# A change to a kernel

A Trainium2 kernel in raw Bass. Each change is traced through the code before it is run; then its result is given, and at the end why.

## The inputs

From the reference program:

~~~python
kernel_name = 'mk_gnn_resnorm_d2_gnn_r32_d3fb3a'
~~~

The reference program's inputs, by name, type and shape:

~~~text
x: float32 [3125, 128]
src: int32 [103125]
dst: int32 [103125]
edge_attr_64: float32 [103125, 64]
edge_weight: float32 [103125]
L1_gnn_W_node: float32 [128, 128]
L1_gnn_W_edge: float32 [128, 64]
L1_gnn_a: float32 [4, 96]
~~~

## The kernel

This version passes the check below. Parts that the changes do not touch are left out, as marked.

~~~python
from contextlib import ExitStack
import numpy as np
import concourse.bass as bass
from concourse import mybir
F32, BF16, I32 = mybir.dt.float32, mybir.dt.bfloat16, mybir.dt.int32
ALU, ACT = mybir.AluOpType, mybir.ActivationFunctionType
AX = mybir.AxisListType
P = 128
N, D, E, DE = 3125, 128, 103125, 64
H, HD = 4, 32
NB = -(-N // P)
NL = N - (NB - 1) * P
NP = NB * P
NT = -(-E // P)
EL = E - (NT - 1) * P
TR = 7
RW = TR * P
RF, RL = divmod(E, RW)
RR = RF + 1
TP = RR * TR
BT = 2 * NB + 1
BTP = BT + 1
HT = BTP // 2
SLOTS = P * NB * BT
REC = 8
SG = 62
SH = SG // 2
NG = NT // SG
assert NG * SG == NT and RR <= P and BT == 51 and HT == 26
LAYERS = 3
EPS = 1e-5
BANK = 512
BPB = BANK // P
RING = 5
assert NB % RING == 0
def banks_of(n):
    return [list(range(s, min(s + BPB, n))) for s in range(0, n, BPB)]
def build(nc, x, src, dst, edge_attr, edge_weight, w_node, w_edge, att, out):
    ctx = ExitStack()
    slots = nc.dram_tensor("slots", (SLOTS + P, REC), F32, kind="Internal").ap()
    adj = nc.dram_tensor("adj", (NB, P, NP), F32, kind="Internal").ap()
    with ctx:
        def sb(name, shape, dt, c=ctx):
            return c.enter_context(nc.sbuf_tensor(name, shape, dt))
        def sem(name):
            return ctx.enter_context(nc.semaphore(name))
        ident = sb("ident", [P, P], F32)
        identb = sb("identb", [P, P], BF16)
        ones = sb("ones", [P, P], F32)
# ... lines 50 to 54 left out
        acc = sb("acc", [P, NB, D], F32)
        rec = sb("rec", [P, TP, REC], F32)
        slot_i = sb("slot_i", [P, TP], I32)
        st_rec = sb("st_rec", [P, 2, SH, REC], F32)
        st_slot = sb("st_slot", [P, 2, SH], I32)
        acat = sb("acat", [P, 3, H], F32)
        wn = sb("wn", [P, D], F32)
        we2 = sb("we2", [P, 2, DE], F32)
        wext = sb("wext", [P, D + 2 * H], F32)
        wedge = sb("wedge", [P, 2 * H], F32)
        with ExitStack() as c:
            src_i, dst_i, w_r = sb("src_i", [P, RW], I32, c), sb("dst_i", [P, RW], I32, c), sb("w_r", [P, RW], F32, c)
            ti = sb("ti", [P, 2, RW], I32, c)
            srcb, dstb = sb("srcb", [P, RW], F32, c), sb("dstb", [P, RW], F32, c)
            src1, dst1 = sb("src1", [P, RW], F32, c), sb("dst1", [P, RW], F32, c)
            same = sb("same", [P, RW], F32, c)
            tmp = sb("tmp", [P, 4, RW], F32, c)
            rank = sb("rank", [P, RW], F32, c)
            lasts = sb("lasts", [P, NB], F32, c)
# ... lines 74 to 94 left out
        with ExitStack() as c:
# ... lines 96 to 109 left out
            msp = sb("msp", [P, 3, H], BF16, c)
            emn = sb("emn", [P, H], F32, c)
            me = sb("me", [P, BTP, H], F32, c)
            ex = sb("ex", [P, BTP, H + 1], F32, c)
            msg = sb("msg", [P, 2, BPB, D], F32, c)
            hsp = sb("hsp", [P, NB, 3, D + 2 * H], BF16, c)
        st = sb("st", [P, 4, NB], F32)
        hx = ablk[:, 0:2, :].rearrange("p r n -> p (r n)")[:, 0:NB * (D + 2 * H)].rearrange("p (b n) -> p b n", b=NB)
        bank = [ctx.enter_context(nc.psum_tensor(f"bank{i}", [P, BANK], F32)) for i in range(8)]
        names = """consts clears ld_idx ld_w ld_x zeroed ea0 ea1 first_ready base_ready ahead_bc
            ahead_ready base_ps wt_ps wt_sb eaT_ps eaT_sb se_ps se_free rec_se place_ready place_ps place_sb
            place_free rec_ready staged armed half0 half1 landed need_ready edge_done
            r3a r3b r3_free0 r3_free1 oh_ready oh_used0 row_ps row_free row_sb diag_ps row_add adj_out
            a0 a1 a2 a3 a4 a_used0 a_used1 a_used2 a_used3 a_used4 stage_sb stage_free lay_ps lay_sb lay_T cur_sb
            x1_ready x1T_ps x1T_sb h_ps h_sb h_split
            r6_in r6_free s6_ready tr_ps tr_sb at_ps at_sb atT_ps z_sb zT_ps zs_sb v_ps m_sb emn_sb mg_ps arg_sb ex_sb
            hg_ps msg_sb msg_used num_free y_sb outs rs_var rs_std""".split()
        s = {n: sem(n) for n in names}
        e_rows = lambda t: t[0:RF * RW].rearrange("(r w) -> r w", w=RW)
# ... lines 129 to 131 left out
        def _(sp):
# ... lines 133 to 136 left out
            for h in range(H):
                sp.dma_start(acat[h * HD:(h + 1) * HD, :, h], att[h, :].rearrange("(k d) -> d k", k=3),
                             allow_slow_non_contiguous=True).then_inc(s["ld_w"], 16)
            sp.dma_start(wn[:, :], w_node).then_inc(s["ld_w"], 16)
            for k in range(2):
                sp.dma_start(we2[:, k, :], w_edge).then_inc(s["ld_w"], 16)
            def load_attr(g, buf, tiles=SH, last=0):
                view = edge_attr[bass.ds(g * (SG * P), SG * P), :] if not last else None
                if view is not None:
                    view = view.rearrange("(k u p) d -> k p u d", k=2, p=P)
                    for k in range(2):
                        sp.dma_start(ea[:, buf, :, k, :], view[k]).then_inc(s[f"ea{buf}"], 16)
                else:
                    e0 = g * SG * P
                    sp.dma_start(ea[:, buf, :, 0, :], edge_attr[e0:e0 + SH * P, :].rearrange("(u p) d -> p u d", p=P))\
                        .then_inc(s[f"ea{buf}"], 16)
                    e0 += SH * P
                    sp.dma_start(ea[:, buf, 0:SH - 1, 1, :],
                                 edge_attr[e0:e0 + (SH - 1) * P, :].rearrange("(u p) d -> p u d", p=P))\
                        .then_inc(s[f"ea{buf}"], 16)
                    e0 += (SH - 1) * P
                    sp.dma_start(ea[0:EL, buf, SH - 1, 1, :], edge_attr[e0:E, :]).then_inc(s[f"ea{buf}"], 16)
            load_attr(0, 0)
            load_attr(1, 1)
# ... lines 161 to 165 left out
            sp.dma_start(xs[0:NL, NB - 1, :], x[(NB - 1) * P:N, :]).then_inc(s["ld_x"], 16)
            sp.dma_start(slots[0:SLOTS, :].rearrange("(p j t) f -> p j (t f)", p=P, j=NB),
                         zrec[:, :].rearrange("p (o n) -> p o n", o=1).broadcast_to([P, NB, BT * REC]))\
                .then_inc(s["zeroed"], 16)
            sp.dma_start(slots[SLOTS:SLOTS + P, :], zrec[:, 0:REC]).then_inc(s["zeroed"], 16)
            with sp.Fori(1, NG // 2) as g2:
                for buf in range(2):
                    sp.wait_ge(s["eaT_ps"], (g2 * 2 + (buf - 1)) * -(-SH // BPB))
                    load_attr(g2 * 2 + buf, buf)
            sp.wait_ge(s["eaT_ps"], (NG - 2) * -(-SH // BPB))
            load_attr(NG - 1, 0, last=1)
            sp.wait_ge(s["landed"], 2 * NG + 2)
            sp.wait_ge(s["edge_done"], 2)
            all_slots = slots[0:SLOTS, :].rearrange("(p t) f -> p (t f)", p=P)
            with sp.Fori(0, NB) as j:
                for c in range(2):
                    sp.wait_ge(s[f"r3_free{c}"], j)
                    n = HT if c == 0 else HT - 1
                    sp.dma_start(r3[:, c, 0:n, :].rearrange("p t f -> p (t f)"),
                                 all_slots[:, bass.ds(j * (BT * REC) + c * HT * REC, n * REC)])\
                        .then_inc(s["r3a" if c == 0 else "r3b"], 16)
            sp.wait_ge(s["adj_out"], 16 * NB)
            with sp.Fori(0, LAYERS * NB // RING) as r:
                for u in range(RING):
                    sp.wait_ge(s[f"a_used{u}"], r)
                    sp.dma_start(ablk[:, u, :], adj[bass.ds((r % (NB // RING)) * RING + u, 1), :, :]
                                 .rearrange("o p n -> (o p) n")).then_inc(s[f"a{u}"], 16)
            sp.wait_ge(s["h_split"], 1)
            with sp.Fori(0, NB) as j:
                sp.wait_ge(s["r6_free"], j)
                sp.dma_start(r6[:, 0:BT, :].rearrange("p t f -> p (t f)"),
                             all_slots[:, bass.ds(j * (BT * REC), BT * REC)]).then_inc(s["r6_in"], 16)
            sp.wait_ge(s["y_sb"], 1)
            sp.dma_start(out[0:(NB - 1) * P, :].rearrange("(b p) d -> p b d", p=P), cur[:, 0:NB - 1, :])\
                .then_inc(s["outs"], 16)
            sp.dma_start(out[(NB - 1) * P:N, :], cur[0:NL, NB - 1, :]).then_inc(s["outs"], 16)
            sp.wait_ge(s["outs"], 32)
        @block.gpsimd
        def _(pool):
            pool.memset(src_i[:, :], -1).then_inc(s["clears"], 1)
            pool.memset(dst_i[:, :], NP - 1).then_inc(s["clears"], 1)
            pool.memset(acat[:, :, :], 0.0).then_inc(s["clears"], 1)
            pool.memset(zrec[:, :], 0.0).then_inc(s["clears"], 1)
            c = s["consts"]
            pool.memset(w_r[:, :], 0.0).then_inc(c, 1)
            pool.memset(ident[:, :], 0.0).then_inc(c, 1)
            pool.memset(identb[:, :], 0.0).then_inc(c, 1)
            pool.memset(ones[:, :], 1.0).then_inc(c, 1)
            pool.memset(upper[:, :], 1.0).then_inc(c, 1)
            pool.memset(xs[:, NB - 1, :], 0.0).then_inc(c, 1)
            pool.memset(trash[:, 1:2], 1.0).then_inc(c, 1)
            pool.memset(zerob[:, :], 0.0).then_inc(c, 1)
            pool.memset(rec[:, :, 3:4], 0.0).then_inc(c, 1)
            pool.wait_ge(c, 9)
            pool.affine_select(out=ident[:, :], in_=ident[:, :], compare_op=ALU.not_equal, fill=1.0, base=0,
                               pattern=[[-1, P]], channel_multiplier=1).then_inc(c, 1)
            pool.affine_select(out=identb[:, :], in_=identb[:, :], compare_op=ALU.not_equal, fill=1.0, base=0,
                               pattern=[[-1, P]], channel_multiplier=1).then_inc(c, 1)
            pool.affine_select(out=upper[:, :], in_=upper[:, :], compare_op=ALU.is_ge, fill=0.0, base=-1,
                               pattern=[[1, P]], channel_multiplier=-1).then_inc(c, 1)
            pool.affine_select(out=trash[:, 1:2], in_=trash[:, 1:2], compare_op=ALU.is_ge, fill=0.0, base=EL - 1,
                               pattern=[[0, 1]], channel_multiplier=-1).then_inc(c, 1)
            pool.iota(trash[:, 0:1], pattern=[[0, 1]], base=SLOTS, channel_multiplier=1,
                      allow_small_or_imprecise_dtypes=True).then_inc(c, 1)
            pool.iota(iota_n[:, :], pattern=[[1, P]], base=1, channel_multiplier=0,
                      allow_small_or_imprecise_dtypes=True).then_inc(c, 1)
            pool.iota(iota_nt[:, :, :], pattern=[[1, P], [0, BTP]], base=1, channel_multiplier=0,
                      allow_small_or_imprecise_dtypes=True).then_inc(c, 1)
            pool.wait_ge(s["zeroed"], 32)
            pool.wait_ge(s["rec_ready"], 1)
            pool.wait_ge(s["rec_se"], NG)
            with pool.Fori(0, NG) as g:
                for k in range(2):
                    half = s[f"half{k}"]
                    pool.wait_ge(half, g * (16 * SH))
                    pool.sem_inc(s["landed"], 1)
                    pool.tensor_copy(st_rec[:, k, :, :], rec[:, bass.ds(g * SG + k * SH, SH), :]).then_inc(s["staged"], 1)
                    pool.tensor_copy(st_slot[:, k, :], slot_i[:, bass.ds(g * SG + k * SH, SH)]).then_inc(s["staged"], 1)
                    pool.wait_ge(s["staged"], g * 4 + (2 * k + 2))
                    pool.sem_inc(s["armed"], 1)
                    for u in range(SH):
                        pool.indirect_dma_start(
                            out=slots, out_offset=bass.IndirectOffsetOnAxis(ap=st_slot[:, k, u:u + 1], axis=0),
                            in_=st_rec[:, k, u, :], in_offset=None).then_inc(half, 16)
            for k in range(2):
                pool.wait_ge(s[f"half{k}"], NG * 16 * SH)
                pool.sem_inc(s["landed"], 1)
        @block.tensor
        def _(pe):
            pe.wait_ge(s["consts"], 16)
            pe.wait_ge(s["ld_w"], 16 * (H + 3))
            pe.transpose(bank[0][:, 0:D], wn[:, :], ident[:, :])
            pe.matmul(bank[1][:, 0:2 * H], wn[:, :], acat[:, 0:2, :].rearrange("p k h -> p (k h)"),
                      start=True, stop=True)
            pe.matmul(bank[2][:, 0:H], we2[:, :, :].rearrange("p k d -> p (k d)"), acat[:, 2, :],
                      start=True, stop=True).then_inc(s["wt_ps"], 1)
            pe.wait_ge(s["first_ready"], 1)
            pe.matmul(bank[3][:, 0:P], ones[:, :], diag[:, :], start=True, stop=True).then_inc(s["ahead_bc"], 1)
            pe.wait_ge(s["ahead_ready"], 1)
            pe.matmul(bank[4][:, 0:NB], ahead[:, :], lasts[:, :], start=True, stop=True).then_inc(s["base_ps"], 1)
            pe.wait_ge(s["wt_sb"], 1)
            chunks = [list(range(u, min(u + BPB, SH))) for u in range(0, SH, BPB)]
            NC = len(chunks)
            def group(g, buf, load_count):
                pe.wait_ge(s[f"ea{buf}"], load_count)
                for ci in range(NC + 1):
                    if ci < NC:
                        r = ci % 2
                        pe.wait_ge(s["eaT_sb"], g * NC + (ci - 1) if ci else g * NC - 0)
                        for k, u in enumerate(chunks[ci]):
                            m = pe.transpose(bank[5 + r][:, k * P:(k + 1) * P],
                                             ea[:, buf, u, :, :].rearrange("p k d -> p (k d)"), ident[:, :])
                        m.then_inc(s["eaT_ps"], 1)
                    if ci >= 1:
                        if ci == 1:
                            pe.wait_ge(s["rec_se"], g)
                        pe.wait_ge(s["eaT_sb"], g * NC + ci)
                        for k, u in enumerate(chunks[ci - 1]):
                            m = pe.matmul(bank[7][:, u * 2 * H:(u + 1) * 2 * H],
                                          eaT[:, (ci - 1) % 2, k * P:(k + 1) * P], wedge[:, :], start=True, stop=True)
                m.then_inc(s["se_ps"], 1)
            with pe.Fori(0, NG // 2) as g2:
                for buf in range(2):
                    group(g2 * 2 + buf, buf, (g2 + 1) * 32)
            group(NG - 1, 0, NG // 2 * 32 + 48)
            pe.wait_ge(s["place_ready"], 1)
            for n in range(4 * TR):
                f, b = n // TR, n % TR
                if n >= 2:
                    pe.wait_ge(s["place_sb"], n - 1)
                a = (rank, w_r, src1, dst1)[f]
                pe.transpose(bank[n % 2][:, 0:P], a[:, b * P:(b + 1) * P], ident[:, :]).then_inc(s["place_ps"], 1)
            groups = banks_of(NB)
            with pe.Fori(0, NB) as j:
                for i in range(NB):
                    if i % BPB == 0:
                        pe.wait_ge(s["row_free"], j * len(groups) + i // BPB)
                    n = 0
                    for t in (2 * i, 2 * i + 1):
                        c, u = divmod(t, HT)
                        if u == 0:
                            pe.wait_ge(s["oh_ready"], j * 2 + (c + 1))
                        for k in range(3):
                            m = pe.matmul(bank[i // BPB][:, i % BPB * P:(i % BPB + 1) * P], oh_d[:, c, :, u],
                                          oh_w[:, c, k, :, u], start=(n == 0), stop=(n == 5))
                            n += 1
                    if i == groups[i // BPB][-1]:
                        m.then_inc(s["row_ps"], 1)
                    elif 2 * i + 1 == HT - 1:
                        m.then_inc(s["oh_used0"], 1)
                pe.wait_ge(s["row_add"], j)
                for k in range(3):
                    m = pe.matmul(bank[7][:, 0:P], oh_d[:, 1, :, BT - 1 - HT], oh_w[:, 1, k, :, BT - 1 - HT],
                                  start=(k == 0), stop=(k == 2))
                m.then_inc(s["diag_ps"], 1)
            with pe.Fori(0, LAYERS) as l:
                pe.wait_ge(s["row_sb"], NB * len(groups))
                pe.wait_ge(s["cur_sb"], l * len(groups) + 1)
                for g, bs in enumerate(groups):
                    pe.matmul(bank[g][:, 0:len(bs) * P], zerob[:, 0:P], zerob[:, 0:len(bs) * P], start=True, stop=False)
                with pe.Fori(0, NB // RING) as r:
                    for u in range(RING):
                        pe.wait_ge(s[f"a{u}"], (l * (NB // RING) + r + 1) * 16)
                        pe.wait_ge(s["stage_sb"], l * NB + r * RING + (u + 1))
                        for g, bs in enumerate(groups):
                            w = len(bs) * P
                            m = pe.matmul(bank[g][:, 0:w], stage[:, u, :], ablk[:, u, g * BANK:g * BANK + w],
                                          start=False, stop=False)
                        m.then_inc(s[f"a_used{u}"], 1)
                for g, bs in enumerate(groups):
                    m = pe.matmul(bank[g][:, 0:len(bs) * P], zerob[:, 0:P], zerob[:, 0:len(bs) * P], start=False, stop=True)
                    m.then_inc(s["lay_ps"], 1)
                for g, bs in enumerate(groups):
                    pe.wait_ge(s["lay_sb"], l * len(groups) + (g + 1))
                    for k, b in enumerate(bs):
                        m = pe.transpose(bank[g][:, k * P:(k + 1) * P], curT[:, b * P:(b + 1) * P], ident[:, :])
# ... lines 342 to 347 left out
            W = D + 2 * H
            for b in range(NB):
                g, k = divmod(b, 3)
                if k == 0:
                    pe.wait_ge(s["x1T_sb"], len(groups))
                    if g >= 8:
                        pe.wait_ge(s["h_sb"], g - 7)
                m = pe.matmul(bank[g % 8][:, k * W:(k + 1) * W], curT[:, b * P:(b + 1) * P], wext[:, :],
                              start=True, stop=True)
                if k == 2 or b == NB - 1:
                    m.then_inc(s["h_ps"], 1)
            pe.wait_ge(s["h_split"], 1)
            NQ = BTP // BPB
            with pe.Fori(0, NB) as j:
                pe.wait_ge(s["num_free"], j)
                pe.wait_ge(s["s6_ready"], j + 1)
                for n in range(2 * NQ):
                    q, k = divmod(n, 2)
                    if n >= 4:
                        pe.wait_ge(s["tr_sb"], j * (2 * NQ) + (n - 3))
                    for v in range(BPB):
                        t = BPB * q + v
                        if k == 0:
                            m = pe.transpose(bank[n % 4][:, v * P:(v + 1) * P], d6[:, t, :], ident[:, :])
                        else:
                            m = pe.transpose(bank[n % 4][:, 0:BANK // 2].bitcast(BF16)[:, v * P:(v + 1) * P],
                                             s6[:, :, t], identb[:, :])
                    m.then_inc(s["tr_ps"], 1)
                for t in range(BT):
                    if t % BPB == 0:
                        pe.wait_ge(s["tr_sb"], j * (2 * NQ) + (2 * (t // BPB) + 2))
                    o = bank[4 + t // 40][:, t % 40 * 3 * H:(t % 40 + 1) * 3 * H]
                    hs = hsp[:, t // 2, :, :] if t < BT - 1 else hsp[:, bass.ds(j, 1), :, :].rearrange("p o k n -> p (o k) n")
# ... lines 381 to 404 left out
                for q in range(NQ + 1):
# ... lines 406 to 416 left out
                    if q >= 1:
                        pe.wait_ge(s["msg_sb"], j * NQ + q)
                        for v in range(BPB):
                            t = BPB * (q - 1) + v
                            if t < BT:
                                pe.matmul(bank[5][:, 0:D], d6[:, t, :], msg[:, (q - 1) % 2, v, :],
                                          start=(t == 0), stop=(t == BT - 1))
                                m = pe.matmul(bank[6][:, 0:H + 1], d6[:, t, :], ex[:, t, :],
                                              start=(t == 0), stop=(t == BT - 1))
                        m.then_inc(s["msg_used"], 1)
        @block.scalar
        def _(act):
            act.wait_ge(s["wt_ps"], 1)
            act.copy(wext[:, 0:D], bank[0][:, 0:D])
            act.copy(wext[:, D:D + 2 * H], bank[1][:, 0:2 * H])
            act.mul(wedge[:, :], ones[:, 0:2 * H], 0.0)
            act.drain()
            act.copy(wedge[0:DE, 0:H], bank[2][0:DE, 0:H])
            act.copy(wedge[DE:2 * DE, H:2 * H], bank[2][DE:2 * DE, 0:H])
            act.drain()
            act.nop().then_inc(s["wt_sb"], 1)
            NC = -(-SH // BPB)
            def group(g):
                for ci in range(NC):
                    act.wait_ge(s["eaT_ps"], g * NC + (ci + 1))
                    w = (min(SH, BPB * (ci + 1)) - BPB * ci) * P
                    act.copy(eaT[:, ci % 2, 0:w], bank[5 + ci % 2][:, 0:w]).then_inc(s["eaT_sb"], 1)
                act.wait_ge(s["se_ps"], g + 1)
                act.copy(rec[:, bass.ds(g * SG, SG), H:2 * H].rearrange("p (k u) f -> p u k f", k=2),
                         bank[7][:, 0:SH * 2 * H].rearrange("p (u k f) -> p u k f", k=2, f=H)).then_inc(s["rec_se"], 1)
            with act.Fori(0, NG // 2) as g2:
                for b in range(2):
                    group(g2 * 2 + b)
            group(NG - 1)
            act.nop().then_inc(s["edge_done"], 1)
            groups = banks_of(NB)
            with act.Fori(0, NB) as j:
                act.wait_ge(s["adj_out"], j * 16)
                for g, bs in enumerate(groups):
                    act.wait_ge(s["row_ps"], j * len(groups) + (g + 1))
                    act.copy(arow[:, g * BANK:g * BANK + len(bs) * P], bank[g][:, 0:len(bs) * P])
                    act.drain()
                    act.nop().then_inc(s["row_free"], 1)
                    act.nop().then_inc(s["row_sb"], 1)
                act.wait_ge(s["row_add"], j + 1)
                act.dma_start(adj[bass.ds(j, 1), :, :].rearrange("o p n -> (o p) n"), arow[:, :])\
                    .then_inc(s["adj_out"], 16)
            with act.Fori(0, LAYERS) as l:
                act.wait_ge(s["cur_sb"], l * len(groups) + 1)
                with act.Fori(0, NB // RING) as r:
                    for u in range(RING):
                        act.wait_ge(s[f"a_used{u}"], l * (NB // RING) + r)
                        act.copy(stage[:, u, :], cur[:, bass.ds(r * RING + u, 1), :].rearrange("p o n -> p (o n)"))\
                            .then_inc(s["stage_sb"], 1)
                for g, bs in enumerate(groups):
                    act.wait_ge(s["lay_ps"], l * len(groups) + (g + 1))
                    act.copy(curT[:, g * BANK:g * BANK + len(bs) * P], bank[g][:, 0:len(bs) * P]).then_inc(s["lay_sb"], 1)
            act.wait_ge(s["rs_var"], 1)
            act.activation(st[:, 2, :], st[:, 1, :], ACT.Sqrt).then_inc(s["rs_std"], 1)
            for g, bs in enumerate(groups):
                act.wait_ge(s["x1T_ps"], g + 1)
                act.copy(curT[:, g * BANK:g * BANK + len(bs) * P], bank[g][:, 0:len(bs) * P]).then_inc(s["x1T_sb"], 1)
            W = D + 2 * H
            for g in range(-(-NB // 3)):
                n = min(NB, 3 * g + 3) - 3 * g
                act.wait_ge(s["h_ps"], g + 1)
                act.copy(hx[:, 3 * g:3 * g + n, :].rearrange("p b n -> p (b n)"), bank[g % 8][:, 0:n * W]).then_inc(s["h_sb"], 1)
            act.wait_ge(s["h_split"], 1)
            NQ = BTP // BPB
            with act.Fori(0, NB) as j:
                act.wait_ge(s["num_free"], j)
                for n in range(2 * NQ):
                    q, k = divmod(n, 2)
                    act.wait_ge(s["tr_ps"], j * (2 * NQ) + (n + 1))
                    if k == 0:
                        act.copy(dT[:, BPB * q:BPB * (q + 1), :].rearrange("p t n -> p (t n)"), bank[n % 4][:, :])\
                            .then_inc(s["tr_sb"], 1)
                    else:
                        act.copy(sT[:, BPB * q:BPB * (q + 1), :].rearrange("p t n -> p (t n)"),
                                 bank[n % 4][:, 0:BANK // 2].bitcast(BF16)).then_inc(s["tr_sb"], 1)
                act.wait_ge(s["m_sb"], j + 1)
# ... lines 498 to 500 left out
            act.wait_ge(s["rs_var"], 2)
            act.activation(st[:, 2, :], st[:, 1, :], ACT.Sqrt).then_inc(s["rs_std"], 1)
        @block.vector
        def _(dve):
            def norm(dest, a, part):
                mean, var, std = st[:, 0, :], st[:, 1, :], st[:, 2, :]
                wide = lambda v: v.rearrange("p (b o) -> p b o", o=1).broadcast_to([P, NB, D])
# ... lines 508 to 516 left out
                dve.drain()
                dve.tensor_scalar(var, var, 1.0 / D, EPS, ALU.mult, ALU.add)
                dve.drain()
                dve.nop().then_inc(s["rs_var"], 1)
                dve.wait_ge(s["rs_std"], part)
                dve.reciprocal(st[:, 3, :], std)
                dve.drain()
                dve.tensor_tensor(dest, a, wide(st[:, 3, :]), ALU.mult)
                dve.drain()
            dve.wait_ge(s["ld_idx"], 64)
            dve.wait_ge(s["consts"], 16)
            dve.tensor_single_scalar(ti[:, 0, :], dst_i[:, :], 7, op=ALU.arith_shift_right)
            dve.tensor_single_scalar(ti[:, 1, :], src_i[:, :], 7, op=ALU.arith_shift_right)
            dve.drain()
            dve.tensor_copy(dstb[:, :], ti[:, 0, :])
            dve.tensor_copy(srcb[:, :], ti[:, 1, :])
            dve.drain()
            dve.tensor_scalar(diag[:, :], ident[:, :], dstb[:, 0:1], None, ALU.mult)
            dve.drain()
            dve.nop().then_inc(s["first_ready"], 1)
            dve.tensor_single_scalar(ti[:, 0, :], dst_i[:, :], P - 1, op=ALU.bitwise_and)
            dve.tensor_single_scalar(ti[:, 1, :], src_i[:, :], P - 1, op=ALU.bitwise_and)
# ... lines 539 to 554 left out
            dve.drain()
            dve.nop().then_inc(s["ahead_ready"], 1)
            dve.wait_ge(s["base_ps"], 1)
            dve.tensor_copy(base[:, :], bank[4][:, 0:NB])
# ... lines 559 to 592 left out
            dve.drain()
            dve.nop().then_inc(s["place_ready"], 1)
            for n in range(4 * TR):
                f, b = n // TR, n % TR
# ... lines 597 to 599 left out
            dve.drain()
            dve.tensor_copy(fix[:, 0:1], slot_i[:, NT - 1:NT])
            dve.drain()
            dve.tensor_tensor(fix[:, 1:2], fix[:, 0:1], trash[:, 0:1], ALU.subtract)
            dve.drain()
            dve.tensor_tensor(fix[:, 0:1], fix[:, 1:2], trash[:, 1:2], ALU.mult)
            dve.drain()
            dve.tensor_tensor(slot_i[:, NT - 1:NT], fix[:, 0:1], trash[:, 0:1], ALU.add)
            dve.drain()
            dve.nop().then_inc(s["rec_ready"], 1)
            dve.nop().then_inc(s["edge_done"], 1)
            dve.wait_ge(s["edge_done"], 2)
            dve.memset(r3[:, 1, HT - 1:HT, :], 0.0)
            iota_h = iota_nt[:, :, 0:HT]
            tall = lambda a: a.rearrange("p (o t) -> p o t", o=1).broadcast_to([P, P, HT])
            def one_hots(j, c):
                dve.wait_ge(s["r3a" if c == 0 else "r3b"], j * 16 + 16)
                r = r3[:, c, :, :]
                dve.tensor_copy(loc[:, c, 0, :], r[:, :, 1])
# ... lines 619 to 622 left out
                dve.drain()
                dve.nop().then_inc(s[f"r3_free{c}"], 1)
                dve.tensor_copy(wsp[:, c, 1, :], wres[:, c, 0, :])
                dve.drain()
                dve.tensor_tensor(wres[:, c, 1, :], wres[:, c, 0, :], wsp[:, c, 1, :], ALU.subtract)
                dve.drain()
                dve.tensor_copy(wsp[:, c, 2, :], wres[:, c, 1, :])
                dve.wait_ge(s["oh_used0" if c == 0 else "diag_ps"], j)
                dve.tensor_tensor(oh_s[:, c, :, :], iota_h, tall(loc[:, c, 0, :]), ALU.is_equal)
                dve.tensor_tensor(oh_d[:, c, :, :], iota_h, tall(loc[:, c, 1, :]), ALU.is_equal)
# ... lines 633 to 635 left out
                dve.drain()
                dve.nop().then_inc(s["oh_ready"], 1)
            def add_diagonal(j):
                dve.wait_ge(s["row_sb"], (j + 1) * len(banks_of(NB)))
                dve.wait_ge(s["diag_ps"], j + 1)
                a = arow[:, bass.ds(j * P, P)]
                dve.tensor_tensor(a, a, bank[7][:, 0:P], ALU.add)
                dve.drain()
                dve.nop().then_inc(s["row_add"], 1)
            one_hots(0, 0)
            one_hots(0, 1)
# ... lines 647 to 652 left out
            NGR = len(groups)
            dve.tensor_copy(cur[:, :, :], xs[:, :, :])
            dve.tensor_scalar(acc[:, :, :], xs[:, :, :], 2.0, None, ALU.mult)
            dve.drain()
            dve.nop().then_inc(s["cur_sb"], 1)
            for l in range(LAYERS):
                for g, bs in enumerate(groups):
# ... lines 660 to 664 left out
                    dve.drain()
                    dve.nop().then_inc(s["cur_sb"], 1)
            norm(cur[:, :, :], acc[:, :, :], 1)
            dve.nop().then_inc(s["x1_ready"], 1)
            dve.wait_ge(s["h_sb"], -(-NB // 3))
            for k in range(3):
# ... lines 671 to 680 left out
            dve.drain()
            dve.nop().then_inc(s["h_split"], 1)
            NQ = BTP // BPB
            RH = HT * H
            with dve.Fori(0, NB) as j:
# ... lines 686 to 693 left out
                dve.drain()
                dve.nop().then_inc(s["s6_ready"], 1)
                dve.wait_ge(s["at_ps"], j + 1)
                for lo, hi, b in ((0, 40, 4), (40, BT, 5)):
# ... lines 698 to 701 left out
                dve.drain()
                dve.nop().then_inc(s["r6_free"], 1)
                dve.scalar_tensor_tensor(out=sc[:, 0:BT, :], in0=sc2[:, 0:BT, :], scalar=0.2, in1=sc2[:, 0:BT, :],
                                         op0=ALU.mult, op1=ALU.max)
                dve.drain()
                dve.nop().then_inc(s["at_sb"], 1)
                dve.wait_ge(s["atT_ps"], j + 1)
                dve.tensor_copy(dlT[0:RH, :, :].rearrange("p k n -> p (k n)"), bank[6][0:RH, 2 * P:4 * P])
# ... lines 710 to 718 left out
                dve.drain()
                dve.nop().then_inc(s["z_sb"], 1)
                dve.wait_ge(s["zT_ps"], j + 1)
                dve.tensor_copy(zs[:, :, :].rearrange("p t h -> p (t h)"), bank[7][:, 0:BTP * H])
                dve.drain()
                dve.nop().then_inc(s["zs_sb"], 1)
                dve.wait_ge(s["v_ps"], j + 1)
                dve.tensor_reduce(mm[:, 0, :], bank[0][:, 0:BT * H].rearrange("p (t h) -> p h t", h=H), AX.X, ALU.max)
# ... lines 727 to 736 left out
                dve.drain()
                dve.nop().then_inc(s["m_sb"], 1)
                dve.wait_ge(s["mg_ps"], j + 1)
                for lo, hi, b in ((0, 40, 1), (40, BT, 2)):
# ... lines 741 to 744 left out
                dve.drain()
                dve.nop().then_inc(s["arg_sb"], 1)
                dve.wait_ge(s["ex_sb"], j + 1)
                for q in range(NQ):
# ... lines 749 to 752 left out
                    dve.tensor_tensor(
                        msg[:, q % 2, 0:n, :].rearrange("p t (h d) -> p t h d", h=H),
                        bank[3 + q % 2][:, 0:n * P].rearrange("p (t h d) -> p t h d", h=H, d=HD),
                        ex[:, BPB * q:BPB * q + n, 0:H].rearrange("p t (h o) -> p t h o", o=1).broadcast_to([P, n, H, HD]),
                        ALU.mult).then_inc(s["msg_sb"], 1)
                dve.wait_ge(s["msg_used"], (j + 1) * NQ)
                dve.wait_ge(s["emn_sb"], j + 1)
# ... lines 760 to 770 left out
                dve.drain()
                dve.nop().then_inc(s["num_free"], 1)
            dve.tensor_tensor(acc[:, :, :], acc[:, :, :], cur[:, :, :], ALU.add)
            dve.drain()
            norm(cur[:, :, :], acc[:, :, :], 2)
            dve.nop().then_inc(s["y_sb"], 1)
INPUTS = ["x", "src", "dst", "edge_attr_64", "edge_weight", "L1_gnn_W_node", "L1_gnn_W_edge", "L1_gnn_a"]
def kernel(**inputs):
# ... lines 779 to 782 left out
    for name in INPUTS:
        a = np.ascontiguousarray(inputs[name])
        arrays[f"in_{name}"] = a
        args.append(nc.dram_tensor(f"in_{name}", a.shape, mybir.dt.from_np(a.dtype), kind="ExternalInput").ap())
    out = nc.dram_tensor("out", (N, D), F32, kind="ExternalOutput").ap()
# ... lines 788 to 791 left out
~~~

## The check

Each version is built for the chip and then run in the instruction-level simulator with its race detector on. The run must end, and the outputs must be finite and agree with the reference within bounds. A version can fail by a data race, a semaphore race, a deadlock, NaN or inf, wrong values, a read of memory that it has not written, or a refusal by the build. The simulator fills memory that was never written with NaN and refuses most reads of bytes that still belong to an earlier tile.

## Change 1, to the kernel above

~~~diff
--- before.py
+++ after.py
@@ -62,6 +62,10 @@
         we2 = sb("we2", [P, 2, DE], F32)
         wext = sb("wext", [P, D + 2 * H], F32)
         wedge = sb("wedge", [P, 2 * H], F32)
+        st = sb("st", [P, 4, NB], F32)
+        upto = sb("upto", [P, NB], F32)
+        need_f = sb("need_f", [P, NB], F32)
+        need = sb("need", [P, NB], I32)
         with ExitStack() as c:
             src_i, dst_i, w_r = sb("src_i", [P, RW], I32, c), sb("dst_i", [P, RW], I32, c), sb("w_r", [P, RW], F32, c)
             ti = sb("ti", [P, 2, RW], I32, c)
@@ -113,12 +117,11 @@
             ex = sb("ex", [P, BTP, H + 1], F32, c)
             msg = sb("msg", [P, 2, BPB, D], F32, c)
             hsp = sb("hsp", [P, NB, 3, D + 2 * H], BF16, c)
-        st = sb("st", [P, 4, NB], F32)
         hx = ablk[:, 0:2, :].rearrange("p r n -> p (r n)")[:, 0:NB * (D + 2 * H)].rearrange("p (b n) -> p b n", b=NB)
         bank = [ctx.enter_context(nc.psum_tensor(f"bank{i}", [P, BANK], F32)) for i in range(8)]
         names = """consts clears ld_idx ld_w ld_x zeroed ea0 ea1 first_ready base_ready ahead_bc
             ahead_ready base_ps wt_ps wt_sb eaT_ps eaT_sb se_ps se_free rec_se place_ready place_ps place_sb
-            place_free rec_ready staged armed half0 half1 landed need_ready edge_done
+            place_free rec_ready staged armed half0 half1 landed need_ready upto_sb upto_ps edge_done
             r3a r3b r3_free0 r3_free1 oh_ready oh_used0 row_ps row_free row_sb diag_ps row_add adj_out
             a0 a1 a2 a3 a4 a_used0 a_used1 a_used2 a_used3 a_used4 stage_sb stage_free lay_ps lay_sb lay_T cur_sb
             x1_ready x1T_ps x1T_sb h_ps h_sb h_split
@@ -174,12 +177,13 @@
                     load_attr(g2 * 2 + buf, buf)
             sp.wait_ge(s["eaT_ps"], (NG - 2) * -(-SH // BPB))
             load_attr(NG - 1, 0, last=1)
-            sp.wait_ge(s["landed"], 2 * NG + 2)
+            sp.wait_ge(s["need_ready"], 1)
             sp.wait_ge(s["edge_done"], 2)
             all_slots = slots[0:SLOTS, :].rearrange("(p t) f -> p (t f)", p=P)
             with sp.Fori(0, NB) as j:
+                sp.wait_ge(s["landed"], sp.value_load(need[0:1, bass.ds(j, 1)], min_val=1, max_val=2 * NG))
                 for c in range(2):
-                    sp.wait_ge(s[f"r3_free{c}"], j)
+                    sp.wait_ge(s[f"r3_free{c}"], j + 1)
                     n = HT if c == 0 else HT - 1
                     sp.dma_start(r3[:, c, 0:n, :].rearrange("p t f -> p (t f)"),
                                  all_slots[:, bass.ds(j * (BT * REC) + c * HT * REC, n * REC)])\
@@ -187,12 +191,12 @@
             sp.wait_ge(s["adj_out"], 16 * NB)
             with sp.Fori(0, LAYERS * NB // RING) as r:
                 for u in range(RING):
-                    sp.wait_ge(s[f"a_used{u}"], r)
+                    sp.wait_ge(s[f"a_used{u}"], r + 1)
                     sp.dma_start(ablk[:, u, :], adj[bass.ds((r % (NB // RING)) * RING + u, 1), :, :]
                                  .rearrange("o p n -> (o p) n")).then_inc(s[f"a{u}"], 16)
             sp.wait_ge(s["h_split"], 1)
             with sp.Fori(0, NB) as j:
-                sp.wait_ge(s["r6_free"], j)
+                sp.wait_ge(s["r6_free"], j + 1)
                 sp.dma_start(r6[:, 0:BT, :].rearrange("p t f -> p (t f)"),
                              all_slots[:, bass.ds(j * (BT * REC), BT * REC)]).then_inc(s["r6_in"], 16)
             sp.wait_ge(s["y_sb"], 1)
@@ -233,25 +237,31 @@
                       allow_small_or_imprecise_dtypes=True).then_inc(c, 1)
             pool.wait_ge(s["zeroed"], 32)
             pool.wait_ge(s["rec_ready"], 1)
-            pool.wait_ge(s["rec_se"], NG)
-            with pool.Fori(0, NG) as g:
+            def scatter(g, k):
+                pool.tensor_copy(st_rec[:, k, :, :], rec[:, bass.ds(g * SG + k * SH, SH), :]).then_inc(s["staged"], 1)
+                pool.tensor_copy(st_slot[:, k, :], slot_i[:, bass.ds(g * SG + k * SH, SH)]).then_inc(s["staged"], 1)
+                pool.wait_ge(s["staged"], g * 4 + (2 * k + 2))
+                pool.sem_inc(s["armed"], 1)
+                for u in range(SH):
+                    pool.indirect_dma_start(
+                        out=slots, out_offset=bass.IndirectOffsetOnAxis(ap=st_slot[:, k, u:u + 1], axis=0),
+                        in_=st_rec[:, k, u, :], in_offset=None).then_inc(s[f"half{k}"], 16)
+            pool.wait_ge(s["rec_se"], 2)
+            for k in range(2):
+                scatter(0, k)
+            with pool.Fori(1, NG) as g:
+                pool.wait_ge(s["rec_se"], g + 2)
                 for k in range(2):
-                    half = s[f"half{k}"]
-                    pool.wait_ge(half, g * (16 * SH))
+                    pool.wait_ge(s[f"half{k}"], g * (16 * SH))
                     pool.sem_inc(s["landed"], 1)
-                    pool.tensor_copy(st_rec[:, k, :, :], rec[:, bass.ds(g * SG + k * SH, SH), :]).then_inc(s["staged"], 1)
-                    pool.tensor_copy(st_slot[:, k, :], slot_i[:, bass.ds(g * SG + k * SH, SH)]).then_inc(s["staged"], 1)
-                    pool.wait_ge(s["staged"], g * 4 + (2 * k + 2))
-                    pool.sem_inc(s["armed"], 1)
-                    for u in range(SH):
-                        pool.indirect_dma_start(
-                            out=slots, out_offset=bass.IndirectOffsetOnAxis(ap=st_slot[:, k, u:u + 1], axis=0),
-                            in_=st_rec[:, k, u, :], in_offset=None).then_inc(half, 16)
+                    scatter(g, k)
             for k in range(2):
                 pool.wait_ge(s[f"half{k}"], NG * 16 * SH)
                 pool.sem_inc(s["landed"], 1)
         @block.tensor
         def _(pe):
+            for u in range(RING):
+                pe.sem_inc(s[f"a_used{u}"], 1)
             pe.wait_ge(s["consts"], 16)
             pe.wait_ge(s["ld_w"], 16 * (H + 3))
             pe.transpose(bank[0][:, 0:D], wn[:, :], ident[:, :])
@@ -271,23 +281,22 @@
                 for ci in range(NC + 1):
                     if ci < NC:
                         r = ci % 2
-                        pe.wait_ge(s["eaT_sb"], g * NC + (ci - 1) if ci else g * NC - 0)
+                        if ci:
+                            pe.wait_ge(s["eaT_sb"], g * NC + (ci - 1))
                         for k, u in enumerate(chunks[ci]):
                             m = pe.transpose(bank[5 + r][:, k * P:(k + 1) * P],
                                              ea[:, buf, u, :, :].rearrange("p k d -> p (k d)"), ident[:, :])
                         m.then_inc(s["eaT_ps"], 1)
                     if ci >= 1:
                         if ci == 1:
-                            pe.wait_ge(s["rec_se"], g)
+                            pe.wait_ge(s["rec_se"], g + 1)
                         pe.wait_ge(s["eaT_sb"], g * NC + ci)
                         for k, u in enumerate(chunks[ci - 1]):
                             m = pe.matmul(bank[7][:, u * 2 * H:(u + 1) * 2 * H],
                                           eaT[:, (ci - 1) % 2, k * P:(k + 1) * P], wedge[:, :], start=True, stop=True)
                 m.then_inc(s["se_ps"], 1)
-            with pe.Fori(0, NG // 2) as g2:
-                for buf in range(2):
-                    group(g2 * 2 + buf, buf, (g2 + 1) * 32)
-            group(NG - 1, 0, NG // 2 * 32 + 48)
+            for buf in range(2):
+                group(buf, buf, 32)
             pe.wait_ge(s["place_ready"], 1)
             for n in range(4 * TR):
                 f, b = n // TR, n % TR
@@ -295,11 +304,18 @@
                     pe.wait_ge(s["place_sb"], n - 1)
                 a = (rank, w_r, src1, dst1)[f]
                 pe.transpose(bank[n % 2][:, 0:P], a[:, b * P:(b + 1) * P], ident[:, :]).then_inc(s["place_ps"], 1)
+            pe.wait_ge(s["upto_sb"], 1)
+            pe.matmul(bank[2][:, 0:NB], ones[:, :], upto[:, :], start=True, stop=True).then_inc(s["upto_ps"], 1)
+            with pe.Fori(1, NG // 2) as g2:
+                for buf in range(2):
+                    group(g2 * 2 + buf, buf, (g2 + 1) * 32)
+            group(NG - 1, 0, NG // 2 * 32 + 48)
             groups = banks_of(NB)
+            pe.wait_ge(s["rec_se"], NG + 1)
             with pe.Fori(0, NB) as j:
                 for i in range(NB):
                     if i % BPB == 0:
-                        pe.wait_ge(s["row_free"], j * len(groups) + i // BPB)
+                        pe.wait_ge(s["row_free"], j * len(groups) + (i // BPB + 1))
                     n = 0
                     for t in (2 * i, 2 * i + 1):
                         c, u = divmod(t, HT)
@@ -313,7 +329,7 @@
                         m.then_inc(s["row_ps"], 1)
                     elif 2 * i + 1 == HT - 1:
                         m.then_inc(s["oh_used0"], 1)
-                pe.wait_ge(s["row_add"], j)
+                pe.wait_ge(s["row_add"], j + 1)
                 for k in range(3):
                     m = pe.matmul(bank[7][:, 0:P], oh_d[:, 1, :, BT - 1 - HT], oh_w[:, 1, k, :, BT - 1 - HT],
                                   start=(k == 0), stop=(k == 2))
@@ -359,7 +375,7 @@
             pe.wait_ge(s["h_split"], 1)
             NQ = BTP // BPB
             with pe.Fori(0, NB) as j:
-                pe.wait_ge(s["num_free"], j)
+                pe.wait_ge(s["num_free"], j + 1)
                 pe.wait_ge(s["s6_ready"], j + 1)
                 for n in range(2 * NQ):
                     q, k = divmod(n, 2)
@@ -426,6 +442,8 @@
                         m.then_inc(s["msg_used"], 1)
         @block.scalar
         def _(act):
+            act.sem_inc(s["rec_se"], 1)
+            act.sem_inc(s["row_free"], len(banks_of(NB)))
             act.wait_ge(s["wt_ps"], 1)
             act.copy(wext[:, 0:D], bank[0][:, 0:D])
             act.copy(wext[:, D:D + 2 * H], bank[1][:, 0:2 * H])
@@ -451,21 +469,21 @@
             act.nop().then_inc(s["edge_done"], 1)
             groups = banks_of(NB)
             with act.Fori(0, NB) as j:
-                act.wait_ge(s["adj_out"], j * 16)
                 for g, bs in enumerate(groups):
                     act.wait_ge(s["row_ps"], j * len(groups) + (g + 1))
                     act.copy(arow[:, g * BANK:g * BANK + len(bs) * P], bank[g][:, 0:len(bs) * P])
                     act.drain()
                     act.nop().then_inc(s["row_free"], 1)
                     act.nop().then_inc(s["row_sb"], 1)
-                act.wait_ge(s["row_add"], j + 1)
+                act.wait_ge(s["row_add"], j + 2)
                 act.dma_start(adj[bass.ds(j, 1), :, :].rearrange("o p n -> (o p) n"), arow[:, :])\
                     .then_inc(s["adj_out"], 16)
+                act.wait_ge(s["adj_out"], j * 16 + 16)
             with act.Fori(0, LAYERS) as l:
                 act.wait_ge(s["cur_sb"], l * len(groups) + 1)
                 with act.Fori(0, NB // RING) as r:
                     for u in range(RING):
-                        act.wait_ge(s[f"a_used{u}"], l * (NB // RING) + r)
+                        act.wait_ge(s[f"a_used{u}"], l * (NB // RING) + r + 1)
                         act.copy(stage[:, u, :], cur[:, bass.ds(r * RING + u, 1), :].rearrange("p o n -> p (o n)"))\
                             .then_inc(s["stage_sb"], 1)
                 for g, bs in enumerate(groups):
@@ -484,7 +502,7 @@
             act.wait_ge(s["h_split"], 1)
             NQ = BTP // BPB
             with act.Fori(0, NB) as j:
-                act.wait_ge(s["num_free"], j)
+                act.wait_ge(s["num_free"], j + 1)
                 for n in range(2 * NQ):
                     q, k = divmod(n, 2)
                     act.wait_ge(s["tr_ps"], j * (2 * NQ) + (n + 1))
@@ -523,6 +541,8 @@
                 dve.drain()
                 dve.tensor_tensor(dest, a, wide(st[:, 3, :]), ALU.mult)
                 dve.drain()
+            for n in ("r3_free0", "r3_free1", "r6_free", "row_add", "num_free"):
+                dve.sem_inc(s[n], 1)
             dve.wait_ge(s["ld_idx"], 64)
             dve.wait_ge(s["consts"], 16)
             dve.tensor_single_scalar(ti[:, 0, :], dst_i[:, :], 7, op=ALU.arith_shift_right)
@@ -607,6 +627,17 @@
             dve.tensor_tensor(slot_i[:, NT - 1:NT], fix[:, 0:1], trash[:, 0:1], ALU.add)
             dve.drain()
             dve.nop().then_inc(s["rec_ready"], 1)
+            for i in range(NB):
+                dve.tensor_scalar(tmp[:, i % 2, :], dstb[:, :], float(i), 0.0, ALU.is_le, ALU.add,
+                                  accum_out=upto[:, i:i + 1])
+                dve.drain()
+            dve.nop().then_inc(s["upto_sb"], 1)
+            dve.wait_ge(s["upto_ps"], 1)
+            dve.tensor_scalar(need_f[:, :], bank[2][:, 0:NB], 1.0 / (SH * P), 1.0, ALU.mult, ALU.add)
+            dve.drain()
+            dve.tensor_scalar(need[:, :], need_f[:, :], float(2 * NG), None, ALU.min)
+            dve.drain()
+            dve.nop().then_inc(s["need_ready"], 1)
             dve.nop().then_inc(s["edge_done"], 1)
             dve.wait_ge(s["edge_done"], 2)
             dve.memset(r3[:, 1, HT - 1:HT, :], 0.0)
~~~

### Trace

1. Hunks in order.
 - `st` moves ahead of the scoped stacks; `upto`, `need_f`, `need` are new permanent buffers.
 - Semaphores `upto_sb`, `upto_ps` are added.
 - SP: `landed` is compared with a loaded `need[j]`; `r3_free`, `a_used`, `r6_free` thresholds rise by one.
 - Pool: `scatter` is peeled for g=0, with per-group `rec_se` waits.
 - PE: `a_used` is pre-incremented; one `eaT_sb` wait is dropped; groups 0 and 1 run before placement; an `upto` matmul goes into bank 2; `rec_se`, `row_free`, `row_add`, `num_free` waits shift.
 - ACT: `rec_se` +1 and `row_free` +7; the `adj_out` wait moves to the loop end.
 - DVE: five pre-increments; counts and `need` are computed.

2. Sizes: NT = 806, NG = 13, SH = 31, so a half group holds 3968 edges. RF = 115, RL = 85, RR = 116. `banks_of(25)` gives 7 groups. For 31 tiles, NC = 8.

3. Does `landed` count exactly the finished halves? At g=1, k=0 Pool waits for `half0 >= 496`, and g=0 put 31*16 = 496 there. Then `landed` = 1. At g=1, k=1 it is 2; at g=12, k=1 it is 24; the tail makes it 26 = 2*NG. Each wait needs the full total issued so far on that semaphore, so no partial DMA increment can satisfy it early. Value n means the first n halves have landed.

4. Is `need` large enough? With c edges in blocks up to j, ceil(c/3968) halves are required. The code forms c/3968 + 1 and converts to I32. For 2.3 it has 3.3, giving 3 by truncation or nearest. For 2.7 it has 3.7, giving 3 or 4. For 3.5 it has 4.5, giving at least 4. All are sufficient. At i=24 the padded `dst_i` (NP-1, block 24) makes c = 114688, or 28.9+1, clipped to 26. A smaller c gives at least 1, so the `value_load` range holds.

5. Does a prefix count identify the last half needed? Only if edges are ordered by destination block. The printed use of each row's first `dstb`, with `ahead` and `lasts`, fits sorted rows, but its deciding arithmetic is left out. Whether `dstb` is rewritten in the omitted DVE lines is likewise unseen. The printed lines give no contrary evidence.

6. Can a read of slots for j race with a running scatter? Later halves hold edges of later blocks, placed in other `(p, j, t)` rows; the last tile's padding goes to `SLOTS + p`. Touched bytes are disjoint. The 31 unordered indirect writes of a half already share the tensor, so separate rows matter there too. For j=24, need is 26, so the r6 phase sees every record.

7. Staging: `scatter(0,k)` writes separate k buffers first; later trips wait for `half{k}` before overwriting. `staged` thresholds are 2, 4, then 6 and 8 at g=1. Both copies finish before the DMA reads. `rec`, `slot_i`, `st_rec`, `st_slot` are permanent, so scatter overlapping the later scoped buffers is not an overlay hazard.

8. Does Pool read edge scores early? `rec_se` starts at 1; group 0 makes it 2, which g=0 awaits. Trip g waits for g+2; g=12 waits for 14 = NG+1. `rec_ready` covers the DVE columns.

9. The dropped PE wait: at group g, ci=0 writes bank 5, last read by copy ci=6 of group g-1. In that group's ci=8 iteration PE waited for `eaT_sb >= (g-1)*8 + 8`. The removed wait was redundant. At g=0, ci=1 the wait is for 0 and passes. Bank 7 waits for `rec_se >= g+1`: 1 initially, 2 after group 0 is copied.

10. PE order after groups 0 and 1: `ea` counts 32 each. SP loads g=2 after `eaT_ps >= 8`, so that buffer is consumed. ACT needs only `eaT_ps` and `se_ps`. Placement uses banks 0 and 1, disjoint from 5, 6, 7. DVE supplies `upto_sb` after placement without needing later groups; PE then supplies `upto_ps`. ACT's reads of bank 2 precede `wt_sb`. No cycle appears.

11. `upto` is complete before the matmul: each accumulation is followed by `dve.drain()`. Alternating `tmp` slices are therefore safe too. `ones` is full F32 [P,P], and the output [P,25] fits bank 2. The `rank`, `src1`, `dst1` transposes are finished and `tmp` is not among their operands. The Trainium skill's vector page warns that same-engine reads need more than issue order; the drains between `need_f`, `need` and `need_ready` answer that. Row 0 of `need` is then readable by SP.

12. Row phase: `row_free` starts at 7. At j=0, group 0 waits for 1 and group 6 for 7. At j=1, group 0 waits for 8, meaning one ACT copy, exactly bank 0 of j=0. At j=24, group 6 waits for 175 = 7 + 168 copies, the copy for j=23. PE may run ahead, but only on freed banks. The Trainium skill's PSUM page makes same-bank overlap an error; here the released bank's copy was drained. `oh_used0` and `diag_ps` still protect the one-hot buffers.

13. `row_add` starts at 1: PE waits for j+1 before bank 7, so j=1 needs the first addition. ACT waits for j+2, meaning this row's addition is done. The DMA finish is then awaited as 16, 32, ..., 400 before `arow` is rewritten. Before the first row PE also waits for `rec_se` 14, closing the older bank 7 read.

14. Remaining biases: `a_used` starts at 1, and SP and ACT wait for r+1 and l*5+r+1; PE adds one per use, giving 15 uses. `r3_free`, `r6_free` and `num_free` all start at 1, with waits j+1. Each biased semaphore is incremented by one engine only. In every case the required number of prior releases remains j. Phase buffers remain guarded by `edge_done >= 2`, reached only after ACT's last group and DVE's `need` calculation.

15. Build: three more [P,25] four-byte arrays cost roughly 300 bytes; the total cannot be formed. `accum_out` is a [P,1] F32 slice and the operations are ordinary vector operations. Its reduction takes the `add` slot.

16. The riskiest access is SP's r3 load while scatters run; `sp.wait_ge(s["landed"], sp.value_load(need...))` closes it given block-sorted edges. The unseen uses of `dstb` keep some doubt. No failure follows from the printed lines, so a pass is forecast.

Verdict before the run: it passes the check (chance of passing: 80 in 100).

### Result

The version passed the check.

## Why change 1 passed

A near version failed with a data race:

~~~text
PsumBankConflict: PSUM bank conflict (core 0): PE WRITE(bank7) and the earlier Activation READ(bank7) both use PSUM bank 7, partitions 0-31, and nothing orders them: the earlier instruction is Activation instruction #122 and engine PE is only synchronized with Activation instructions through #121.
Prior Instruction I-2511 : ACT TensorCopy wait:S[se_ps]>=13 out=[dt.float32@rec_set+5956:[[6496, 128], [8, 31], [248, 2], [1, 4]]] in=[dt.float32@bank7_set:[[512, 128], [1, 248]]]  update:S[rec_se]++1
[cut]
~~~

From that version to this one:

~~~diff
--- before.py
+++ after.py
@@ -312,4 +312,5 @@
             group(NG - 1, 0, NG // 2 * 32 + 48)
             groups = banks_of(NB)
+            pe.wait_ge(s["rec_se"], NG + 1)
             with pe.Fori(0, NB) as j:
                 for i in range(NB):
~~~

The fragile place is PSUM bank 7 at the handover from edge scores to the first diagonal matmul. ACT's last group copy reads `bank[7]` and raises `rec_se`. Starting from 1, it reaches 1 + 13 = 14 = `NG + 1`. Inside `group(12)`, PE waits only for 13, the copy of group 11, and its last `eaT_sb` wait (104) covers only the final eaT copy.

The kernel before the change had a chain: Pool waited for `rec_se >= NG`, SP for all of `landed`, then r3, DVE and `oh_ready`. Hunk 3 lets row 0 start on `need[0]` halves and hunk 5 lets Pool scatter early, so that chain no longer has to cover the last copy.

`edge_done` does not replace it: ACT raises it by a `nop` with no drain. The PSUM page says such an increment is not a completion signal.

The near version lacks only `pe.wait_ge(s["rec_se"], NG + 1)`. Its message names the `bank7` read waiting on `se_ps>=13`, with PE ordered only through #121. The PE write is unnumbered; likely it is the `diag_ps` matmul. The rule, from message and page: different engines on one bank and quadrant need an order carried by the increment of the instruction itself or of a later compute instruction of its engine, or by one that follows a drain, as `row_free` does here.

On a chip. No chip run of this version is shown, and a pass in the simulator leaves that open.

The trace in hindsight. The forecast was right. Step 13 decided it: "PE also waits for rec_se 14, closing the older bank 7 read". It did not say why `edge_done` fails to do this.

Step 14 is false at "reached only after ACT's last group": the `nop` can fire before the last copy ends, and the near run shows PE unordered with #122. Step 14's "In every case the required number of prior releases remains j" is false for `a_used`: it is r for SP and l*5 + r for ACT.

Step 5 rested on left-out lines for block order and `dstb`; the pass shows only that the resulting `need` values were sufficient for this input in the simulator; the deciding lines stay unprinted. Step 16 ranked SP's early load as the riskiest access; the run offers no failing version without that wait (not run).

To carry over. When a change lets a later phase start before an earlier one has fully drained, list each PSUM bank the two phases share and find a wait on the increment attached to the last reader or to a later compute instruction of its engine, or on one that follows a drain. An increment on a trailing `nop` without a drain, or a wait that covers the reader, before it does not show that the reader finished.
